# A change to a kernel

A Trainium2 kernel in raw Bass for eight cores. Each change is traced through the code before it is run; then its result is given, and at the end why.

## The inputs

From the reference program:

~~~python
kernel_name = 'mk_seq_preln_d1_jaxref_1024_17a599'
~~~

The reference program's inputs, by name, type and shape, before any split over the cores:

~~~text
L0_attn_x: float32 [8, 2048, 1024]
L0_attn_W_in: float32 [4096, 1024]
L0_attn_A_log: float32 [2048, 16]
L0_attn_W_B: float32 [16, 2048]
L0_attn_W_C: float32 [16, 2048]
L0_attn_W_dt: float32 [2048, 2048]
L0_attn_b_dt: float32 [2048]
L0_attn_D: float32 [2048]
L0_attn_output_gate: float32 [1]
L0_attn_W_out: float32 [1024, 2048]
L0_ffn_w_gate: float32 [4096, 1024]
L0_ffn_w_up: float32 [4096, 1024]
L0_ffn_w_down: float32 [1024, 4096]
~~~

## The kernel

This version passes the check below. Parts that the changes do not touch are left out, as marked.

~~~python
import contextlib
import numpy as np
import concourse.bass as bass
import concourse.mybir as mybir
from concourse.bass_utils import run_bass_kernel_spmd
F32 = mybir.dt.float32
F16 = mybir.dt.float16
BF16 = mybir.dt.bfloat16
FP8 = mybir.dt.float8e4
ALU = mybir.AluOpType
ACTF = mybir.ActivationFunctionType
AXX = mybir.AxisListType.X
L, D, E, N, II = 2048, 1024, 2048, 16, 4096
CH, NCH = 512, 4
EC, DC = E // 128, D // 128
SL = EC * N
END = NCH * SL
BEGIN, STOP = -80, END + 170
EPS = 1e-5
MAGIC = 12582912.0
MAGIC16 = 1536.0
CAP = 30.0
RA, RH, RC = 6, 6, 6
RF, RI = 5, 3
def spread(start, width, items):
    return [(start + i * width // len(items), it) for i, it in enumerate(items)]
def o_parts(p):
    return [(("o", p, h, d), s) for h in range(2) for d in range(2) for s in range(4)]
def gu_parts(p, halves):
    out = []
    for pairs in halves:
        for ic in range(8):
            for h in pairs:
                for kind in "gu":
                    out += [((kind, p, ic, 2 * h + i), 0) for i in range(2)]
    return out
def d_parts(p, h):
    return [(("d", p, h, d), s) for d in range(2) for s in range(8)]
def xz_parts(ch):
    return ([(("x", ch, c), 0) for c in range(EC)]
            + [(("z", ch, c), 0) for c in range(EC)])
def dt_parts(ch, c):
    return [(("dt", ch, c), s) for s in range(2)]
def stage_parts(ch):
# ... lines 45 to 55 left out
    for c in range(EC):
        ahead = ch * EC + c + 2
        items = dt_parts(ahead // EC, ahead % EC) if ahead < NCH * EC else []
        if ch == 0 and c % 2 == 1:
            items += [(("z", 0, j), 0) for j in (c, c + 1) if j < EC]
        rest = ffn[:nf[c]]
        ffn = ffn[nf[c]:]
        more = xz[:nx[c]]
        xz = xz[nx[c]:]
        if c == 13 and ch + 1 < NCH:
            more = more + [(("bc", ch + 1), s) for s in range(2)]
        if c == 14 and ch + 1 < NCH:
            more = more + [(("bt", ch + 1), 0)]
        out += spread(t0 + c * N, N, items + more + rest)
    return out
def first_parts():
    out = [(-50 + 2 * c, (("x", 0, c), 0)) for c in range(EC)]
    out += [(-18, (("bc", 0), 0)), (-17, (("bc", 0), 1)), (-15, (("bt", 0), 0))]
    for c in range(2):
        out += [(-13 + 2 * c + s, q) for s, q in enumerate(dt_parts(0, c))]
    return out + [(-8, (("z", 0, 0), 0))]
def last_parts():
    p = NCH - 1
    out = [(END + 8 + i + i // 8 * 6, q) for i, q in enumerate(o_parts(p))]
    out += [(END + 36 + i, q) for i, q in enumerate(gu_parts(p, [(0,), (1,)]))]
    out += [(END + 114 + i, q) for i, q in enumerate(d_parts(p, 0))]
    out += [(END + 136 + i, q) for i, q in enumerate(d_parts(p, 1))]
    return out
PARTS = first_parts()
# ... lines 85 to 90 left out
FIRST, FINAL = {}, {}
# ... lines 92 to 94 left out
PARTNER = {}
# ... lines 96 to 98 left out
while _i < len(_zg):
    a, b = _zg[_i], _zg[_i + 1] if _i + 1 < len(_zg) else None
    if b is not None and a[0] == b[0] and _at[b] - _at[a] <= 4:
        PARTNER[b] = a
        _i += 1
    _i += 1
BANKS = 3
BANK, BEFORE = {}, {}
EVICT = {}
SILU = {}
_free = [(-10**6, None)] * BANKS
_timed, _now = [], -10**6
for _t, (_key, _s) in PARTS:
    _t = _now = max(_t, _now)
    if _s == FIRST[_key]:
        _n = 2 if _key[0] in "od" else 1
        _order = sorted(range(BANKS), key=lambda b: _free[b][0])[:_n]
        _t = _now = max(_t, *(_free[b][0] + 1 for b in _order))
        BANK[_key] = _order
        BEFORE[_key] = [_free[b][1] for b in _order]
# ... lines 119 to 131 left out
PARTS = _timed
ORD = {part: i + 1 for i, (_, part) in enumerate(PARTS)}
SLOT = {part: t for t, part in PARTS}
def ends(key):
    return SLOT[key, FINAL[key]]
def part_value(key):
    return ORD[key, FINAL[key]]
AT = {e: {} for e in ("pe", "act", "dve", "pool", "sp")}
def put(engine, t, *what):
    AT[engine].setdefault(t, []).append(what)
for _t, (_key, _s) in PARTS:
    put("pe", _t, _key, _s)
ACT_ORD, DVE_ORD = {}, {}
# ... lines 145 to 150 left out
ZNUM = {k: n for n, k in enumerate(q[0] for _, q in PARTS if q[0][0] == "z")}
for _key in FINAL:
# ... lines 153 to 160 left out
    elif _key[0] == "bt":
        for q in range(4):
            _c0 = (_key[1] - 1) * SL + 15 * N if _key[1] else -12
            put("dve", max(_c0 + 4 * q + 4, _t + 1), "diag", _key[1], q)
            put("sp", max(_c0 + 4 * q + 5, _t + 1), "cload", _key[1], q)
    elif _key[0] == "u":
        put("dve", _t + 1, "peak", _key)
# ... lines 168 to 182 left out
for _p in range(NCH):
    _t1 = EVICT["u", _p, 7, 1][1]
    _t2 = EVICT["u", _p, 7, 3][1]
    for _h, _t in ((0, _t1), (1, max(_t2, _t1 + 4))):
        put("dve", _t + 2, "qscale", _p, _h)
        for i in range(2):
# ... lines 189 to 192 left out
XT = []
# ... lines 194 to 199 left out
for _p in range(NCH):
# ... lines 201 to 204 left out
    for _h in range(2):
        _d1 = EVICT["d", _p, 0, 1][1]
        _t = EVICT["u", _p, 7, 3][1] + 4 if _h == 0 else _d1 + 3
        if _p == 0:
            _t = max(_t, SL + 11 * N + 11)
        XT += [("d", 4 * _p + 2 * _h + i, _t + i, 0) for i in range(2)]
XUSE = {(k, tg): i for i, (k, tg, _, _) in enumerate(XT)}
for _k, _tg, _t, _t2 in XT:
    put("sp", _t, "xload", _k, _tg)
    if _k == "n":
        put("dve", _t2, "stat", "n", _tg)
        put("act", _t2 + 1, "rstd", "n", _tg)
        put("dve", _t2 + 1, "ln1", _tg)
        put("sp", _t2 + 2, "xnstore", _tg)
put("sp", BEGIN + 12, "xnturn", 0)
put("sp", -40, "xnturn", 1)
put("sp", 14 * N + 8, "xnturn", 2)
put("sp", SL + 14 * N + 8, "xnturn", 3)
PREP = []
for _i, (_pass, _m, _j) in enumerate([(a, m, j) for a in ("abs", "tern") for m in range(2)
                                      for j in range(32)]):
    PREP.append((_pass, _m, _j, 2 * _i))
for _i, (_pass, _m, _j) in enumerate([(a, 2, j) for a in ("abs", "tern")
                                      for j in range(32)]):
    PREP.append((_pass, _m, _j, SL + 5 * N + 2 + (_i * 96) // 64 + (6 if _i >= 32 else 0)))
NP0 = 128
for _i, (_pass, _m, _j, _t) in enumerate(PREP):
    put("sp", _t - (4 if _i < NP0 else 2), "pload", _i)
    put("act", _t, _pass, _i)
    if _pass == "abs" and _j == 31:
        put("dve", _t + 1 if _m == 2 else _t, "psum", _m)
    if _pass == "tern":
        put("dve", _t + 1, "tern", _i)
        put("sp", _t + 2, "pstore", _i)
NB = sorted([(t2, "n", tg) for k, tg, _, t2 in XT if k == "n"]
            + [(t, w[0], 4 * w[1] + w[2]) for t, ws in AT["dve"].items() for w in ws
               if w[0] == "ln2"])
NBUSE = {(k, i): n for n, (_, k, i) in enumerate(NB)}
NB_TERN = sum(t < PREP[NP0 + 32][3] for t, _, _ in NB)
assert all(t < PREP[NP0 + 32][3] or t > PREP[-1][3] + 2 for t, _, _ in NB)
LN = {w[1:]: n for n, w in enumerate(
    w for t in sorted(AT["dve"]) for w in AT["dve"][t] if w[0] == "stat")}
for _p in range(NCH):
    for _g in range(4):
        _t = (_p + 1) * SL + (6 if _g == 3 else _g + (3 if _p == 0 else -6))
        put("sp", _t, "yload", _p, _g)
for _k in range(NCH * EC):
    put("dve", _k * N + N + 3, "yev", _k)
    put("pool", _k * N + N + 3, "gate", _k)
    put("sp", _k * N + N + 4, "ystore", _k)
    put("sp", _k * N + N - 2, "zload", _k)
CASTS = ([("x", i) for i in range(4)] + [("dt", 0), ("z", 0), ("dt", 1), ("dt", 2),
         ("z", 1), ("dt", 3), ("dt", 4), ("z", 2), ("dt", 5), ("z", 3), ("dt", 6),
         ("dt", 7), ("o", 0), ("o", 1)])
CAST = {c: i for i, c in enumerate(CASTS)}
for _i in range(len(CASTS)):
    put("pool", BEGIN + _i if _i < 8 else 4 + 6 * (_i - 8), "cast", _i)
def tile_of(key, s):
    kind = key[0]
    if kind == "dt":
        return "F", ("wdt", key[1], key[2])
    if kind == "o":
        return "F", ("wo", key[1], key[2], key[3], s)
    if kind in "gu":
        h = key[3] // 2 if key[1] == NCH - 1 else 0
        return "F", ("w" + kind, key[1], h, key[2])
    if kind == "d":
        return "F", ("wd", key[1], key[2], key[3], s // 2)
    if kind in "xz":
        return "I", ("w" + kind, key[1], key[2])
    return None, None
RING = {"F": [], "I": []}
WIDX, NEED, DONE = {}, {}, {}
for _t, (_key, _s) in PARTS:
    _r, _w = tile_of(_key, _s)
    if _r:
        if _w not in WIDX:
            WIDX[_w] = len(RING[_r])
            RING[_r].append(_w)
            NEED[_w] = _t
        DONE[_w] = (_t, ORD[_key, _s])
for _r, _size, _lead in (("F", RF, 24), ("I", RI, 20)):
    for _i, _w in enumerate(RING[_r]):
        _t = max(NEED[_w] - _lead, BEGIN + 14)
        if _w[0:2] == ("wd", 0):
            _t = max(_t, PREP[-1][3] + 3)
        if _i >= _size:
            _t = max(_t, DONE[RING[_r][_i - _size]][0] + 1)
        assert _t < NEED[_w], (_w, _t, NEED[_w])
        put("sp", _t, "wload", _r, _i)
for _eng, _table in (("act", ACT_ORD), ("dve", DVE_ORD)):
    _n = 0
    for _t in sorted(AT[_eng]):
        for _w in AT[_eng][_t]:
            if _w[0] == "evict":
                _n += 2 if _w[1][0] in "od" else 1
                _table[_w[1]] = _n
def exp_value(tau):
    t = tau // 2 * 2 - 4
    return tau + 1 + min(max(t // 2, 0), (END - SL) // 2)
def u_value(j):
    return j + 1 + max(0, j - 2)
def y_value(q):
    return q + 1 + min(q + 3, END // 2)
def build_program():
    nc = bass.Bass("TRN2", target_bir_lowering=False)
    def given(name, shape):
        return nc.dram_tensor(name, shape, F32, kind="ExternalInput").ap()
    x_in = given("x", [L, D])
    w_in = given("w_in", [32 * 128, 1024])
    w_dt = given("w_dt", [16 * 128, 2048])
    w_out = given("w_out", [8 * 128, 2048])
    w_ffn = [given("w_g", [1024, 4096]), given("w_u", [1024, 4096]),
             given("w_d", [1024, 4096])]
    w_bc = given("w_bc", [128, EC * 32])
    a_log = given("a_log", [128, SL])
    b_dt = given("b_dt", [128, EC])
    d_vec = given("d_vec", [128, EC])
    gate = given("gate", [1])
    out = nc.dram_tensor("out", [L, D], F32, kind="ExternalOutput").ap()
    def kept(name, shape, dtype):
        return nc.dram_tensor(name, shape, dtype).ap()
    win_s = kept("win_s", [32 * 128, 1024], BF16)
    wdt_s = kept("wdt_s", [16 * 128, 2048], BF16)
    wout_s = kept("wout_s", [8 * 128, 2048], BF16)
    wq_s = [kept(f"wq{i}_s", [1024, 4096], FP8) for i in range(3)]
    xn_s = kept("xn_s", [NCH, DC, CH, 128], BF16)
    iq_s = kept("iq_s", [2 * NCH, DC, 256, 128], BF16)
    q2_s = kept("q2_s", [2 * NCH, 32, 256, 128], BF16)
    w_s = kept("w_s", [NCH * EC, 4, 128, 128], BF16)
    sz_s = kept("sz_s", [NCH * EC, 128, CH], BF16)
    yb_s = kept("yb_s", [NCH, EC, 128, CH], BF16)
    bc_s = kept("bc_s", [NCH, 32, CH], BF16)
    x1_s = kept("x1_s", [L, D], F32)
    base = contextlib.ExitStack()
    def keep(name, shape, dtype, **k):
        return base.enter_context(nc.sbuf_tensor(name, shape, dtype, **k))
    def region(rows):
        with contextlib.ExitStack() as es:
            return [es.enter_context(nc.sbuf_tensor(n, s, d, is_transpose_dest=t))
                    for n, s, d, t in rows]
    xnF = keep("xnF", [128, DC * CH], BF16, is_transpose_dest=True)
    xqF = keep("xqF", [128, DC * CH], BF16, is_transpose_dest=True)
    wT = [keep(f"wT{i}", [128, CH], BF16, is_transpose_dest=True) for i in range(3)]
    xs = keep("xs", [128, 2 * EC * CH], BF16)
    dtb = keep("dtb", [128, 3 * CH], BF16)
    wv = keep("wv", [128, CH], BF16)
    szb = keep("szb", [128, 2 * CH], BF16)
    szev = keep("szev", [128, 2 * CH], BF16)
    a_t = keep("a_t", [128, RA * CH], F32)
    H_t = keep("H_t", [128, RH * CH], F32)
    hc = keep("hc", [128, RC * CH], BF16)
    diag = keep("diag", [128, 4 * N * 128], BF16)
    Cb = keep("Cb", [128, N * CH], BF16)
    ysum = keep("ysum", [128, CH], F32)
    yb = keep("yb", [128, 2 * CH], BF16)
    xt = keep("xt", [128, 2 * D], F32)
    xc = keep("xc", [128, D], F32)
    nb = keep("nb", [128, 2 * D], BF16)
    wF = keep("wF", [128, RF * 2048], BF16)
    wI = keep("wI", [128, RI * 1024], BF16)
    spt = keep("spt", [128, CH], F32)
    A_all = keep("A_all", [128, SL], F32)
    h_state = keep("h_state", [128, SL], F32)
    wbc = keep("wbc", [128, EC * 32], BF16)
    BCsb = keep("BCsb", [32, CH], BF16)
    BT = keep("BT", [128, 4 * N], BF16)
    ident = keep("ident", [128, 128], BF16)
    ones = keep("ones", [128, 128], F32)
    D_all = keep("D_all", [128, EC], F32)
    bdt = keep("bdt", [128, EC], F32)
    bcap = keep("bcap", [128, EC], F32)
    cst = keep("cst", [128, 4], F32)
    cols = keep("cols", [128, 8], F32)
    gcol = keep("gcol", [128, 2], F32)
    acc = keep("acc", [128, 96], F32)
    asum = keep("asum", [128, 1], F32)
    st = keep("st", [128, 16], F32)
    lnc = keep("lnc", [128, 4], F32)
    sgam = keep("sgam", [128, 16], F32)
    suam = keep("suam", [128, 16], F32)
    beta = keep("beta", [128, 16], F32)
    qsc = keep("qsc", [128, 16], F32)
    pk = keep("pk", [128, 32], F32)
    pkm = keep("pkm", [128, 4], F32)
    (gu,) = region([("gu", [128, 4 * II], BF16, False)])
    (q2F,) = region([("q2F", [128, 4 * II], BF16, True)])
    (ybr,) = region([("ybr", [128, EC * CH], BF16, False)])
    pf0, p16a, p8a = region([("pf0", [128, 4 * 1024], F32, False),
                             ("p16a", [128, 2 * 1024], BF16, False),
                             ("p8a", [128, 4 * 1024], FP8, False)])
    u_ps = base.enter_context(nc.psum_tensor("u_ps", [128, 2048], F32))
    y_ps = base.enter_context(nc.psum_tensor("y_ps", [128, CH], F32))
    ps = [base.enter_context(nc.psum_tensor(f"ps{i}", [128, CH], F32))
          for i in range(BANKS)]
    sem = nc.alloc_semaphore
    def sems(name, n):
        return [sem(f"{name}{i}") for i in range(n)]
    s_con, s_aexp, s_ident, s_ready = (sem(n) for n in ("con", "aexp", "ident", "ready"))
    s_cast = sems("cast", len(CASTS))
    s_wbc = sem("wbc_in")
    s_scan, s_exp, s_hc, s_uy = (sem(n) for n in ("scan", "exp", "hc", "uy"))
    s_part, s_actev, s_dveev = sem("part"), sem("actev"), sem("dveev")
    s_soft, s_w, s_wst, s_wt = sem("soft"), sem("wmul"), sem("wst"), sems("wt", 3)
# ... lines 409 to 423 left out
    def blk(t, i, w=CH):
        return t[:, i * w:(i + 1) * w]
    def u_tile(tau):
        pair = u_ps[:, tau // 2 % 2 * 1024:tau // 2 % 2 * 1024 + 1024]
        return pair.rearrange("p (t n) -> p t n", n=2)[:, :, tau % 2]
    def slots(engine):
        for t in range(BEGIN, STOP):
            yield t, AT[engine].get(t, [])
    def pbuf(i):
        return blk(pf0, i % 4, 1024) if i < NP0 else blk(xt, (i - NP0) % 2, D)
    def p16buf(i):
        if i < NP0:
            return blk(p16a, i % 2, 1024)
        return blk(nb, i % 2, D)
    def p8buf(i):
        if i < NP0:
            return blk(p8a, i % 4, 1024)
        return xc[:, :].bitcast(FP8)[:, i % 4 * 1024:i % 4 * 1024 + 1024]
    def sync_program(sp):
# ... lines 443 to 447 left out
        def x_free(i):
            if i < 2:
                return
            kind, tg = XT[i - 2][0:2]
            if kind == "n":
                sp.wait_ge(s_ln1, tg + 1)
            elif kind == "o":
                sp.wait_ge(s_x1st[i % 2], 16 * (tg // 2 + 1))
                sp.wait_ge(s_ln2, tg + 1)
            else:
                sp.wait_ge(s_outst[i % 2], 16 * (tg // 2 + 1))
        def x_load(kind, tg):
            i = XUSE[kind, tg]
            x_free(i)
            rows = slice(tg * 128, tg * 128 + 128)
            if kind == "d":
                sp.wait_ge(s_x1st[i % 2], 16 * (tg // 2 + 1))
                if tg < 4:
                    sp.wait_ge(s_pact, len(PREP))
                    sp.wait_ge(s_pdve, 96)
            src = x1_s if kind == "d" else x_in
            sp.dma_start(out=blk(xt, i % 2, D), in_=src[rows, :]
                         ).then_inc(s_xl[i % 2], 16)
        def xn_store(tg):
            n = NBUSE["n", tg]
            sp.wait_ge(s_ln1, tg + 1)
            sp.dma_start(out=xn_s[tg // 4, :, tg % 4 * 128:tg % 4 * 128 + 128, :]
                         .rearrange("d t j -> t d j"),
                         in_=blk(nb, n % 2, D).rearrange("t (d j) -> t d j", j=128)
                         ).then_inc(s_nbst[n % 2], 16)
        def xn_turn(ch):
            for tg in (4 * ch + 2, 4 * ch + 3):
                n = NBUSE["n", tg]
                sp.wait_ge(s_nbst[n % 2], 16 * (n // 2 + 1))
            if ch > 1:
                sp.wait_ge(s_part, part_value(("z", ch - 1, EC - 1)))
            dst = xqF if ch == 0 else xnF
            sp.dma_start(out=dst[:, :], in_=xn_s[ch].rearrange("d t j -> (d t) j"),
                         transpose=True).then_inc(s_xnF, 16)
# ... lines 487 to 524 left out
        def w_store(key):
            k = key[1] * EC + key[2]
            sp.wait_ge(s_w, k + 1)
            sp.dma_start(out=w_s[k].rearrange("b d t -> d b t"),
                         in_=wv[:, :].rearrange("d (b t) -> d b t", b=4)
                         ).then_inc(s_wst, 16)
        def w_turn(key):
            k = key[1] * EC + key[2]
            sp.wait_ge(s_wst, 16 * (k + 1))
            if k >= 3:
                sp.wait_ge(s_uy, u_value((k - 3) * 8 + 7))
            sp.dma_start(out=wT[k % 3][:, :], in_=w_s[k].rearrange("b d t -> (b d) t"),
                         transpose=True).then_inc(s_wt[k % 3], 16)
        def z_store(key):
            k, n = key[1] * EC + key[2], ZNUM[key]
            sp.wait_ge(s_actev, ACT_ORD[key])
            sp.dma_start(out=sz_s[k], in_=blk(szev, n % 2)).then_inc(s_szst[n % 2], 16)
        def z_load(k):
            n = ZNUM["z", k // EC, k % EC]
            sp.wait_ge(s_szst[n % 2], 16 * (n // 2 + 1))
            if k >= 2:
                sp.wait_ge(s_yb, k - 1)
            sp.dma_start(out=blk(szb, k % 2), in_=sz_s[k]).then_inc(s_szl[k % 2], 16)
        def bc_store(ch):
            sp.wait_ge(s_actev, ACT_ORD["bc", ch])
            sp.dma_start(out=bc_s[ch], in_=BCsb[:, :]).then_inc(s_bcst, 16)
        def c_load(ch, q):
            sp.wait_ge(s_bcst, 16 * (ch + 1))
            if ch > 0:
                sp.wait_ge(s_hc, ch * SL - N + 4 * q + 4)
            sp.dma_start(out=Cb[:, 4 * q * CH:(4 * q + 4) * CH]
                         .rearrange("p (n t) -> p n t", n=4),
                         in_=bc_s[ch, N + 4 * q:N + 4 * q + 4, :].partition_broadcast(128)
                         ).then_inc(s_cb[q], 16)
        def y_store(k):
            sp.wait_ge(s_yb, k + 1)
            sp.dma_start(out=yb_s[k // EC, k % EC], in_=blk(yb, k % 2)
                         ).then_inc(s_ybst[k % 2], 16)
# ... lines 563 to 576 left out
        def x1_store(p, b):
            tg = 4 * p + b
            i = XUSE["o", tg]
            sp.wait_ge(s_dveev, DVE_ORD["o", p, b // 2, 1])
            sp.dma_start(out=x1_s[tg * 128:tg * 128 + 128, :], in_=blk(xt, i % 2, D)
                         ).then_inc(s_x1st[i % 2], 16)
        def iq_store(p, b):
            tg = 4 * p + b
            n = NBUSE["ln2", tg]
            sp.wait_ge(s_ln2, tg + 1)
            sp.dma_start(out=iq_s[tg // 2, :, b % 2 * 128:b % 2 * 128 + 128, :]
                         .rearrange("d t j -> t d j"),
                         in_=blk(nb, n % 2, D).rearrange("t (d j) -> t d j", j=128)
                         ).then_inc(s_nbst[n % 2], 16)
        def iq_turn(p, h):
            for b in (2 * h, 2 * h + 1):
                n = NBUSE["ln2", 4 * p + b]
                sp.wait_ge(s_nbst[n % 2], 16 * (n // 2 + 1))
            if h == 0:
                if p > 0:
                    sp.wait_ge(s_part, part_value(("u", p - 1, 7, 3)))
                else:
                    sp.wait_ge(s_part, part_value(("z", 0, EC - 1)))
            sp.dma_start(out=blk(xqF, h, 2048),
                         in_=iq_s[2 * p + h].rearrange("d t j -> (d t) j"),
                         transpose=True).then_inc(s_xqF, 16)
        def q2_store(p, b):
            sp.wait_ge(s_q2, 4 * p + b + 1)
            sp.dma_start(out=q2_s[2 * p + b // 2, :, b % 2 * 128:b % 2 * 128 + 128, :]
                         .rearrange("k t j -> t k j"),
                         in_=blk(gu, b, II).rearrange("t (k j) -> t k j", j=128)
                         ).then_inc(s_q2st[b // 2], 16)
        def q2_turn(p, h, half):
            sp.wait_ge(s_q2st[h], 32 * (p + 1))
            at = h * 8192 + half * 4096
            sp.dma_start(out=q2F[:, at:at + 4096],
                         in_=q2_s[2 * p + h, 16 * half:16 * half + 16]
                         .rearrange("k t j -> (k t) j"),
                         transpose=True).then_inc(s_q2F[h], 16)
        def out_store(p, b):
            tg = 4 * p + b
            i = XUSE["d", tg]
            sp.wait_ge(s_dveev, DVE_ORD["d", p, b // 2, 1])
            sp.dma_start(out=out[tg * 128:tg * 128 + 128, :], in_=blk(xt, i % 2, D)
                         ).then_inc(s_outst[i % 2], 16)
        def p_load(i):
            m, j = PREP[i][1:3]
            if i < NP0:
                if i >= 4:
                    sp.wait_ge(s_pact, i - 3)
                    if PREP[i - 4][0] == "tern":
                        sp.wait_ge(s_p16, i - 4 - 64 + 1)
                s = s_pl0[i % 4]
            else:
                n = i - NP0
                if n == 0:
                    sp.wait_ge(s_ln2, 4)
                    for s in s_x1st:
                        sp.wait_ge(s, 32)
                if n >= 2:
                    sp.wait_ge(s_pact, i - 1)
                    if PREP[i - 2][0] == "tern":
                        sp.wait_ge(s_p16, i - 2 - 96 + 1)
                s = s_pl1[n % 2]
            rows = slice(j // 4 * 128, j // 4 * 128 + 128)
            sp.dma_start(out=pbuf(i),
                         in_=w_ffn[m][rows, j % 4 * 1024:j % 4 * 1024 + 1024]
                         ).then_inc(s, 16)
        def p_store(i):
            m, j = PREP[i][1:3]
            v = i - 64 if i < NP0 else i - 96
            sp.wait_ge(s_pdve, v + 1)
            rows = slice(j // 4 * 128, j // 4 * 128 + 128)
            s = s_pst0 if i < NP0 else s_pst1
            sp.dma_start(out=wq_s[m][rows, j % 4 * 1024:j % 4 * 1024 + 1024],
                         in_=p8buf(i)).then_inc(s[i % 4], 16)
        for t, work in slots("sp"):
            for w in work:
                if w[0] == "wload":
                    w_load(*w[1:])
                elif w[0] == "xload":
                    x_load(*w[1:])
                elif w[0] == "xnstore":
                    xn_store(w[1])
                elif w[0] == "xnturn":
                    xn_turn(w[1])
                elif w[0] == "wstore":
                    w_store(w[1])
                elif w[0] == "wturn":
                    w_turn(w[1])
                elif w[0] == "zstore":
                    z_store(w[1])
                elif w[0] == "zload":
                    z_load(w[1])
                elif w[0] == "bcstore":
                    bc_store(w[1][1])
                elif w[0] == "cload":
                    c_load(*w[1:])
                elif w[0] == "ystore":
                    y_store(w[1])
                elif w[0] == "yload":
                    y_load(*w[1:])
                elif w[0] == "x1store":
                    x1_store(*w[1:])
                elif w[0] == "iqstore":
                    iq_store(*w[1:])
                elif w[0] == "iqturn":
                    iq_turn(*w[1:])
                elif w[0] == "q2store":
                    q2_store(*w[1:])
                elif w[0] == "q2turn":
                    q2_turn(*w[1:])
                elif w[0] == "outstore":
                    out_store(*w[1:])
                elif w[0] == "pload":
                    p_load(w[1])
                else:
                    p_store(w[1])
        for s in s_outst:
            sp.wait_ge(s, 16 * 8)
    def gpsimd_program(gp):
        gp.memset(ident[:, :], 1.0)
        gp.drain()
        gp.affine_select(ident[:, :], ident[:, :], [[-1, 128]], ALU.is_equal, 0.0,
                         base=0, channel_multiplier=1).then_inc(s_ident, 1)
        gp.dma_start(out=wbc[:, :], in_=w_bc[:, :]).then_inc(s_wbc, 16)
        def cast(i):
            kind, j = CASTS[i]
            if i >= 3:
                gp.wait_ge(s_cast[i - 3], 16)
            if kind in "xz":
                r = slice((j + (4 if kind == "z" else 0)) * 512,
                          (j + (4 if kind == "z" else 0)) * 512 + 512)
                dst, src = win_s, w_in
            elif kind == "dt":
                r, dst, src = slice(j * 256, j * 256 + 256), wdt_s, w_dt
            else:
                r, dst, src = slice(j * 512, j * 512 + 512), wout_s, w_out
            gp.dma_start(out=dst[r, :], in_=src[r, :]).then_inc(s_cast[i], 16)
        for t, work in slots("pool"):
            for w in work:
                if w[0] == "cast":
                    cast(w[1])
            if 0 <= t < END:
                if t % SL < N and t % 4 == 0:
                    gp.wait_ge(s_cb[t % SL // 4], 16 * (t // SL + 1))
                gp.wait_ge(s_scan, t + 1)
                gp.tensor_tensor(blk(hc, t % RC), blk(H_t, t % RH), blk(Cb, t % N),
                                 ALU.mult).then_inc(s_hc, 1)
            for w in work:
                if w[0] == "gate":
                    k = w[1]
                    gp.wait_ge(s_yev, k + 1)
                    gp.wait_ge(s_szl[k % 2], 16 * (k // 2 + 1))
                    if k >= 2:
                        gp.wait_ge(s_ybst[k % 2], 16 * (k // 2))
                    gp.tensor_tensor(blk(yb, k % 2), ysum[:, :], blk(szb, k % 2),
                                     ALU.mult).then_inc(s_yb, 1)
    def scalar_program(sc):
        sc.preload_act_table_set("natural_log_exp_and_others")
        sc.wait_ge(s_con, 64)
        sc.activation(A_all[:, :], A_all[:, :], ACTF.Exp).then_inc(s_aexp, 1)
        sc.activation(gcol[:, 0:1], gcol[:, 0:1], ACTF.Exp, scale=-1.0
                      ).then_inc(s_aexp, 1)
        sc.wait_ge(s_ready, 2)
        def carry(tau):
            sc.wait_ge(s_scan, tau + 2)
            if tau + 1 < END - SL:
                at = tau % SL
                r = tau % RH
                src = H_t[:, r * CH:(r + 2) * CH].rearrange("p (n t) -> p n t", n=2)
                sc.copy(h_state[:, at:at + 2], src[:, :, CH - 1]).then_inc(s_exp, 1)
        def decay(tau):
            k = tau // N
            if tau % N == 0:
                sc.wait_ge(s_dveev, DVE_ORD["dt", k // EC, k % EC])
            sc.activation(blk(a_t, tau % RA), blk(dtb, k % 3), ACTF.Exp,
                          scale=A_all[:, tau % SL:tau % SL + 1]).then_inc(s_exp, 1)
        def soft(step, key):
            k = key[1] * EC + key[2]
            c = key[2]
            if step == "relu":
                sc.wait_ge(s_part, part_value(key))
                if k > 0:
                    sc.wait_ge(s_w, k)
                sc.activation(spt[:, :], ps[BANK[key][0]][:, :], ACTF.Relu,
                              bias=bcap[:, c:c + 1], scale=-1.0).then_inc(s_soft, 1)
            elif step == "dexp":
                sc.wait_ge(s_soft, 3 * k + 1)
                sc.activation(spt[:, :], spt[:, :], ACTF.Exp, bias=cst[:, 0:1],
                              scale=-1.0).then_inc(s_soft, 1)
            else:
                sc.wait_ge(s_soft, 3 * k + 2)
                sc.activation(spt[:, :], spt[:, :], ACTF.Ln, bias=cst[:, 1:2]
                              ).then_inc(s_soft, 1)
        def evict(key):
            src = ps[BANK[key][0]]
            sc.wait_ge(s_part, part_value(key))
            if key[0] == "x":
                ch, c = key[1:]
                if ch >= 2 and c == 0:
                    sc.wait_ge(s_yev, (ch - 1) * EC - 1)
                if ch >= 2 and c == EC - 1:
                    sc.wait_ge(s_yev, (ch - 1) * EC)
                sc.copy(blk(xs, ch % 2 * EC + c), src[:, :]).then_inc(s_actev, 1)
            elif key[0] == "bc":
                if key[1] > 0:
                    sc.wait_ge(s_bcst, 16 * key[1])
                    sc.wait_ge(s_part, part_value(("bt", key[1] - 1)))
                sc.copy(BCsb[:, :], src[0:32, :]).then_inc(s_actev, 1)
            elif key[0] == "z":
                n = ZNUM[key]
                if n >= 2:
                    sc.wait_ge(s_szst[n % 2], 16 * (n // 2))
                sc.activation(blk(szev, n % 2), src[:, :], ACTF.Silu
                              ).then_inc(s_actev, 1)
            else:
                _, p, ic, b = key
                if ic == 0:
                    sc.wait_ge(s_ln2, 4 * p + b + 1)
                sc.activation(blk(gu, b * 8 + ic), src[:, :], ACTF.Silu,
                              scale=sgam[:, 4 * p + b:4 * p + b + 1]
                              ).then_inc(s_actev, 1)
        def rstd(kind, tg):
            n = LN[kind, tg]
            sc.wait_ge(s_var, n + 1)
            sc.activation(lnc[:, 1:2], lnc[:, 1:2], ACTF.Ln, bias=cst[:, 3:4]
                          ).then_inc(s_rstd, 1)
            sc.wait_ge(s_rstd, 2 * n + 1)
            sc.activation(lnc[:, 1:2], lnc[:, 1:2], ACTF.Exp, scale=-0.5
                          ).then_inc(s_rstd, 1)
        def tile_in(i):
            if i < NP0:
                sc.wait_ge(s_pl0[i % 4], 16 * (i // 4 + 1))
            else:
                sc.wait_ge(s_pl1[(i - NP0) % 2], 16 * ((i - NP0) // 2 + 1))
        def mean_pass(i):
            m, j = PREP[i][1:3]
            tile_in(i)
            sc.activation(pbuf(i), pbuf(i), ACTF.Abs,
                          accum_out=acc[:, m * 32 + j:m * 32 + j + 1]
                          ).then_inc(s_pact, 1)
        def value_pass(i):
            m = PREP[i][1]
            tile_in(i)
            sc.wait_ge(s_mcol, m + 1)
            sc.activation(pbuf(i), pbuf(i), ACTF.Identity, bias=cst[:, 2:3],
                          scale=cols[:, 2 * m + 1:2 * m + 2]).then_inc(s_pact, 1)
        for t, work in slots("act"):
            if t % 2 == 0:
                if 2 <= t <= END:
                    carry(t - 2)
                if 0 <= t + 4 < END:
                    decay(t + 4)
                    decay(t + 5)
            silu = [w for w in work if w[0] == "evict" and w[1][0] in "zg"]
            for w in work:
                if w[0] in ("relu", "dexp", "dln"):
# ... lines 835 to 849 left out
    def vector_program(ve):
# ... lines 851 to 865 left out
        def moments(kind, tg):
            i = XUSE[kind, tg]
            tile = blk(xt, i % 2, D)
            if kind == "n":
                ve.wait_ge(s_xl[i % 2], 16 * (i // 2 + 1))
            else:
                ve.wait_ge(s_dveev, DVE_ORD["o", tg // 4, tg % 4 // 2, 1])
            ve.bn_stats(st[:, 0:6], tile[:, 0:512])
            ve.bn_stats(st[:, 6:12], tile[:, 512:1024])
            ve.drain()
            ve.bn_aggr(lnc[:, 0:2], st[:, 0:12])
            ve.drain().then_inc(s_var, 1)
        def nb_free(n):
            if n >= 2:
                ve.wait_ge(s_nbst[n % 2], 16 * (n // 2))
        def ln1(tg):
            i, n = XUSE["n", tg], NBUSE["n", tg]
            tile = blk(xt, i % 2, D)
            nb_free(n)
            ve.wait_ge(s_rstd, 2 * LN["n", tg] + 2)
            ve.tensor_scalar(blk(nb, n % 2, D), tile, lnc[:, 0:1], lnc[:, 1:2],
                             ALU.subtract, ALU.mult).then_inc(s_ln1, 1)
        def ln2(p, b):
# ... lines 889 to 895 left out
            ve.drain()
            ve.tensor_reduce(lnc[:, 2:3], xc[:, :], AXX, ALU.max,
                             apply_absolute_value=True)
            ve.drain()
# ... lines 900 to 915 left out
        def evict(key):
            kind = key[0]
            src = ps[BANK[key][0]]
            if kind == "dt":
# ... lines 920 to 923 left out
                ve.scalar_tensor_tensor(blk(dtb, k % 3), src[:, :], bdt[:, c:c + 1],
                                        spt[:, :], ALU.add, ALU.max
                                        ).then_inc(s_dveev, 1)
                if k > 0:
# ... lines 928 to 938 left out
            elif kind == "ms":
                m = key[1]
                ve.tensor_scalar(cols[:, 2 * m:2 * m + 1], src[:, 0:1],
                                 1.0 / (D * II), 1e-5, ALU.mult, ALU.max
                                 ).then_inc(s_dveev, 1)
                ve.drain()
                ve.reciprocal(cols[:, 2 * m + 1:2 * m + 2], cols[:, 2 * m:2 * m + 1])
                ve.drain().then_inc(s_mcol, 1)
            elif kind == "u":
                _, p, ic, b = key
                tg = 4 * p + b
                s = blk(gu, b * 8 + ic)
                ve.wait_ge(s_actev, ACT_ORD["g", p, ic, b])
                ve.scalar_tensor_tensor(s, src[:, :], suam[:, tg:tg + 1], s,
                                        ALU.mult, ALU.mult).then_inc(s_dveev, 1)
            else:
                _, p, h, d = key
                for j in range(2):
                    tg = 4 * p + 2 * h + j
                    i = XUSE[kind, tg]
                    tile = xt[:, i % 2 * D + d * 512:i % 2 * D + d * 512 + 512]
                    col = gcol[:, 1:2] if kind == "o" else beta[:, tg:tg + 1]
                    if d == 0:
                        ve.wait_ge(s_xl[i % 2], 16 * (len(
                            [q for q in range(i + 1) if q % 2 == i % 2])))
                    ve.scalar_tensor_tensor(tile, ps[BANK[key][j]][:, :], col, tile,
                                            ALU.mult, ALU.add).then_inc(s_dveev, 1)
        def peak(key):
            _, p, ic, b = key
            ve.wait_ge(s_dveev, DVE_ORD[key])
            ve.tensor_reduce(pk[:, b * 8 + ic:b * 8 + ic + 1], blk(gu, b * 8 + ic), AXX,
                             ALU.max, apply_absolute_value=True).then_inc(s_peak, 1)
        def q_scale(p, h):
            g = slice(4 * p + 2 * h, 4 * p + 2 * h + 2)
            m = pkm[:, 0:2]
            ve.drain()
            ve.tensor_reduce(m, pk[:, h * 16:h * 16 + 16]
                             .rearrange("t (b o) -> t b o", b=2), AXX, ALU.max)
            ve.drain()
            ve.tensor_scalar_max(m, m, 1e-5)
            ve.drain()
            ve.tensor_scalar(beta[:, g], m, 1.0 / 127.0, cols[:, 4:5],
                             ALU.mult, ALU.mult)
            ve.reciprocal(qsc[:, g], m)
            ve.drain()
            ve.tensor_scalar_mul(qsc[:, g], qsc[:, g], 127.0)
            ve.drain().then_inc(s_qs, 1)
        def quantise(p, b):
            tg = 4 * p + b
            v = blk(gu, b, II)
            v16 = v.bitcast(F16)
            ve.tensor_scalar(v16, v, qsc[:, tg:tg + 1], MAGIC16, ALU.mult, ALU.add)
            ve.drain()
            ve.tensor_scalar_add(v, v16, -MAGIC16).then_inc(s_q2, 1)
        def diagonal(ch, q):
            ve.wait_ge(s_dveev, DVE_ORD["bt", ch])
            if ch == 0:
                ve.wait_ge(s_ident, 1)
            else:
                ve.wait_ge(s_uy, u_value((ch * SL - N + 4 * q + 2) // 2))
            for i in range(2):
                dst = diag[:, :].rearrange("t (b q j n) -> t b q j n", b=4, q=8, n=2)[
                    :, :, 2 * q + i, :, :]
                col = BT[:, :].rearrange("t (b q n) -> t b q n", b=4, n=2)[
                    :, :, 2 * q + i, :]
                for b in range(4):
                    o = ve.tensor_tensor(
                        dst[:, b, :, :], ident[:, :].unsqueeze(2).to_broadcast([128, 128, 2]),
                        col[:, b, :].unsqueeze(1).to_broadcast([128, 128, 2]), ALU.mult)
            ve.drain().then_inc(s_diag, 1)
        def mean_sum(m):
            ve.wait_ge(s_pact, 32 * (m + 1) if m < 2 else NP0 + 32)
            if m > 0:
                ve.wait_ge(s_mcol, m)
            ve.reduce_sum(asum[:, :], acc[:, 32 * m:32 * m + 32], AXX
                          ).then_inc(s_asum, 1)
        def ternary(i):
            v = i - 64 if i < NP0 else i - 96
            ve.wait_ge(s_pact, i + 1)
            if i >= NP0:
                for j, s in enumerate(s_nbst):
                    ve.wait_ge(s, 16 * ((NB_TERN + 1 - j) // 2))
                if v >= 68:
                    ve.wait_ge(s_pst1[i % 4], 16 * ((v - 64) // 4))
            elif v >= 4:
                ve.wait_ge(s_pst0[i % 4], 16 * (v // 4))
            ve.drain()
            ve.tensor_scalar(p16buf(i), pbuf(i), MAGIC, 1.0, ALU.subtract, ALU.min
                             ).then_inc(s_p16, 1)
            ve.drain()
            ve.tensor_scalar(p8buf(i), p16buf(i), -1.0, None, ALU.max, saturate=False
                             ).then_inc(s_pdve, 1)
        def y_evict(k):
            ve.wait_ge(s_uy, y_value(8 * k + 7))
            if k > 0:
                ve.wait_ge(s_yb, k)
            ve.scalar_tensor_tensor(ysum[:, :], blk(xs, k // EC % 2 * EC + k % EC),
                                    D_all[:, k % EC:k % EC + 1], y_ps[:, :],
                                    ALU.mult, ALU.add).then_inc(s_yev, 1)
        def scan(tau):
            if tau % 2 == 0:
                ve.wait_ge(s_uy, u_value(tau // 2))
                ve.wait_ge(s_exp, exp_value(tau + 1))
            at = tau % SL
            ve.tensor_tensor_scan(blk(H_t, tau % RH), blk(a_t, tau % RA), u_tile(tau),
                                  h_state[:, at:at + 1], ALU.mult, ALU.add
                                  ).then_inc(s_scan, 1)
        for t, work in slots("dve"):
            for w in work:
                if w[0] == "stat":
                    moments(*w[1:])
                elif w[0] == "ln1":
                    ln1(w[1])
                elif w[0] == "ln2":
                    ln2(*w[1:])
                elif w[0] == "evict":
                    evict(w[1])
                elif w[0] == "peak":
                    peak(w[1])
                elif w[0] == "qscale":
                    q_scale(*w[1:])
                elif w[0] == "q2":
                    quantise(*w[1:])
                elif w[0] == "diag":
                    diagonal(*w[1:])
                elif w[0] == "psum":
                    mean_sum(w[1])
                elif w[0] == "tern":
                    ternary(w[1])
                else:
                    y_evict(w[1])
            if 0 <= t < END:
                scan(t)
    def tensor_program(te):
        te.wait_ge(s_ident, 1)
        te.wait_ge(s_ready, 2)
        def bank_free(key):
            for before in BEFORE[key]:
                if before is not None:
                    if EVICT[before][0] == "act":
                        te.wait_ge(s_actev, ACT_ORD[before])
                    else:
                        te.wait_ge(s_dveev, DVE_ORD[before])
        def weights(key, s):
            ring, w = tile_of(key, s)
            i = WIDX[w]
            if ring == "F":
                te.wait_ge(s_wf[i % RF], 16 * (i // RF + 1))
                return blk(wF, i % RF, 2048)
            te.wait_ge(s_wi[i % RI], 16 * (i // RI + 1))
            return blk(wI, i % RI, 1024)
        def part(key, s):
            kind = key[0]
            if s == 0:
                bank_free(key)
            b0 = ps[BANK[key][0]]
            if kind == "dt":
                _, ch, c = key
                wt = weights(key, s)
                if c == 0 and s == 0:
                    te.wait_ge(s_actev, ACT_ORD["x", ch, EC - 1])
                for k in range(8 * s, 8 * s + 8):
                    m = te.matmul(b0[:, :], blk(wt, k, 128), blk(xs, ch % 2 * EC + k),
                                  start=(k == 0), stop=(k == EC - 1))
            elif kind in "xz":
                _, ch, c = key
                wt = weights(key, s)
                if kind == "x" and c == 0:
                    te.wait_ge(s_xnF, 16 * (ch + 1))
                src = xqF if ch == 0 else xnF
                for k in range(DC):
                    m = te.matmul(b0[:, :], blk(wt, k, 128), blk(src, k),
                                  start=(k == 0), stop=(k == DC - 1))
            elif kind == "bc":
                ch = key[1]
                if s == 0:
                    te.wait_ge(s_wbc, 16)
                    te.wait_ge(s_actev, ACT_ORD["x", ch, EC - 1])
                for k in range(8 * s, 8 * s + 8):
                    m = te.matmul(b0[0:32, :], blk(wbc, k, 32),
                                  blk(xs, ch % 2 * EC + k),
                                  start=(k == 0), stop=(k == EC - 1))
            elif kind == "bt":
                te.wait_ge(s_actev, ACT_ORD["bc", key[1]])
                for b in range(4):
                    m = te.matmul(b0[:, b * 32:b * 32 + 32], blk(BCsb, b, 128),
                                  ident[0:32, 0:32], start=True, stop=True)
            elif kind == "ms":
                te.wait_ge(s_asum, key[1] + 1)
                m = te.matmul(b0[:, 0:1], ones[:, :], asum[:, :], start=True, stop=True)
            elif kind in "gu":
                _, p, ic, b = key
                wt = weights(key, s).bitcast(FP8)
                if kind == "g" and ic == 0 and b % 2 == 0:
                    te.wait_ge(s_xqF, 16 * (2 * p + b // 2 + 1))
                for k in range(DC):
                    at = b // 2 * 2048 + k * 256 + b % 2 * 128
                    m = te.matmul(b0[:, :], xqF[:, at:at + 128], blk(wt, k),
                                  start=(k == 0), stop=(k == DC - 1))
            elif kind == "o":
                _, p, h, d = key
                wt = weights(key, s)
                if h == 0 and d == 0 and s == 0:
                    te.wait_ge(s_ybr, 64 * (p + 1))
                for k in range(4):
                    for j in range(2):
                        at = (4 * s + k) * CH + (2 * h + j) * 128
                        m = te.matmul(ps[BANK[key][j]][:, :], ybr[:, at:at + 128],
                                      blk(wt, k), start=(s == 0 and k == 0),
                                      stop=(s == 3 and k == 3))
            else:
                _, p, h, d = key
                wt = weights(key, s).bitcast(FP8)
                if d == 0 and s == 0:
                    te.wait_ge(s_q2F[h], 32 * (p + 1))
                for k in range(4):
                    for j in range(2):
                        at = h * 8192 + (4 * s + k) * 256 + j * 128
                        m = te.matmul(ps[BANK[key][j]][:, :], q2F[:, at:at + 128],
                                      blk(wt, s % 2 * 4 + k),
                                      start=(s == 0 and k == 0),
                                      stop=(s == 7 and k == 3))
            m.then_inc(s_part, 1)
        def y_pair(q):
            te.wait_ge(s_hc, 2 * q + 2)
            if q % 8 == 0 and q > 0:
                te.wait_ge(s_yev, q // 8)
            for tau in (2 * q, 2 * q + 1):
                m = te.matmul(y_ps[:, :], ident[:, :], blk(hc, tau % RC),
                              start=(tau % N == 0), stop=(tau % N == N - 1))
            m.then_inc(s_uy, 1)
        def u_pair(j):
            k = j // 8
            if j % 8 == 0:
                te.wait_ge(s_wt[k % 3], 16 * (k // 3 + 1))
            if k % EC == 0 and j % 2 == 0:
                te.wait_ge(s_diag, 4 * (k // EC) + j % 8 // 2 + 1)
            if j >= 2:
                te.wait_ge(s_scan, 2 * j - 2)
            for b in range(4):
                at = j % 2 * 1024 + b * 256
                dg = (b * 8 + j % 8) * 256
                m = te.matmul(u_ps[:, at:at + 256], blk(wT[k % 3], b, 128),
                              diag[:, dg:dg + 256], start=True, stop=True)
            m.then_inc(s_uy, 1)
        for t, work in slots("pe"):
            if t % 2 == 0:
                if 0 <= t - 4 < END:
                    y_pair((t - 4) // 2)
                if 0 <= t + 2 < END:
                    u_pair((t + 2) // 2)
            for key, s in work:
                part(key, s)
    with nc.Block() as block:
        block.sync(sync_program)
        block.gpsimd(gpsimd_program)
        block.scalar(scalar_program)
        block.vector(vector_program)
        block.tensor(tensor_program)
    return nc
def tiles(w, rows, cols):
    r, k = w.shape
    t = w.reshape(r // rows, rows, k // cols, cols // 128, 128)
    return np.ascontiguousarray(t.transpose(0, 2, 4, 3, 1)).reshape(-1, cols // 128 * rows)
def kernel(L0_attn_x, L0_attn_W_in, L0_attn_A_log, L0_attn_W_B, L0_attn_W_C,
           L0_attn_W_dt, L0_attn_b_dt, L0_attn_D, L0_attn_output_gate,
           L0_attn_W_out, L0_ffn_w_gate, L0_ffn_w_up, L0_ffn_w_down):
    def f(a):
        return np.asarray(a, dtype=np.float32)
    xs = np.ascontiguousarray(f(L0_attn_x))
    by_tile = lambda v: np.ascontiguousarray(
        f(v).reshape(EC, 128, -1).transpose(1, 0, 2).reshape(128, -1))
    bc = np.concatenate([f(L0_attn_W_B), f(L0_attn_W_C)], axis=0)
    weights = {
        "w_in": tiles(f(L0_attn_W_in), 128, 1024),
        "w_dt": tiles(f(L0_attn_W_dt), 128, 2048),
        "w_out": tiles(f(L0_attn_W_out), 512, 512),
        "w_g": tiles(f(L0_ffn_w_gate), 512, 1024),
        "w_u": tiles(f(L0_ffn_w_up), 512, 1024),
        "w_d": tiles(f(L0_ffn_w_down), 512, 1024),
        "w_bc": tiles(bc, 32, 2048),
        "a_log": by_tile(L0_attn_A_log),
        "b_dt": by_tile(L0_attn_b_dt),
        "d_vec": by_tile(L0_attn_D),
        "gate": np.ascontiguousarray(f(L0_attn_output_gate)),
    }
    nc = build_program()
    in_maps = []
    for b in range(8):
        m = {"x": np.ascontiguousarray(xs[b])}
        m.update(weights)
        in_maps.append(m)
    res = run_bass_kernel_spmd(nc, in_maps, core_ids=list(range(8)))
    return np.stack([np.asarray(r["out"], dtype=np.float32)
                     for r in res.results], axis=0)
~~~

## The check

Each version is built for the chip and then run in the instruction-level simulator with its race detector on. The run must end, and the outputs must be finite and agree with the reference within bounds. A version can fail by a data race, a semaphore race, a deadlock, NaN or inf, wrong values, a read of memory that it has not written, or a refusal by the build. The simulator fills memory that was never written with NaN and refuses most reads of bytes that still belong to an earlier tile.

## Change 1, to the kernel above

~~~diff
--- before.py
+++ after.py
@@ -303,9 +303,9 @@
     t = tau // 2 * 2 - 4
     return tau + 1 + min(max(t // 2, 0), (END - SL) // 2)
 def u_value(j):
-    return j + 1 + max(0, j - 2)
+    return j + 1 + max(0, j - 3)
 def y_value(q):
-    return q + 1 + min(q + 3, END // 2)
+    return q + 1 + min(q + 4, END // 2)
 def build_program():
     nc = bass.Bass("TRN2", target_bir_lowering=False)
     def given(name, shape):
@@ -1039,6 +1039,8 @@
             if tau % 2 == 0:
                 ve.wait_ge(s_uy, u_value(tau // 2))
                 ve.wait_ge(s_exp, exp_value(tau + 1))
+                if tau >= RH:
+                    ve.wait_ge(s_hc, tau - RH + 2)
             at = tau % SL
             ve.tensor_tensor_scan(blk(H_t, tau % RH), blk(a_t, tau % RA), u_tile(tau),
                                   h_state[:, at:at + 1], ALU.mult, ALU.add
@@ -1183,10 +1185,10 @@
             m.then_inc(s_uy, 1)
         for t, work in slots("pe"):
             if t % 2 == 0:
+                if 0 <= t + 2 < END:
+                    u_pair((t + 2) // 2)
                 if 0 <= t - 4 < END:
                     y_pair((t - 4) // 2)
-                if 0 <= t + 2 < END:
-                    u_pair((t + 2) // 2)
             for key, s in work:
                 part(key, s)
     with nc.Block() as block:
~~~

### Trace

1. The diff, hunk by hunk.
 - `u_value(j)`: `max(0, j - 2)` becomes `max(0, j - 3)`. It is a threshold on `s_uy`, used by `scan`, `diagonal` and `w_turn`.
 - `y_value(q)`: `q + 3` becomes `q + 4`. It is a threshold on `s_uy`, used in `y_evict`.
 - `scan`: even steps with `tau >= RH` gain `ve.wait_ge(s_hc, tau - RH + 2)`, which concerns the `H_t` ring of six.
 - Tensor loop: `u_pair((t + 2) // 2)` now precedes `y_pair((t - 4) // 2)`. The pairs touch `u_ps`, `y_ps`, `hc`, `wT` and `diag`.

2. Are the new thresholds the true counts? In slot t, j = (t+2)/2 and q = (t-4)/2 = j-3.
 - When `u_pair(j)` ends, j+1 u increments and y pairs 0..j-4 are counted, which is j+1+max(0, j-3).
 - When `y_pair(q)` ends, u pairs 0..q+3 are counted, which is q+4 capped at END//2 = 512.
 - Trips: u_value(3) = 4, u_value(20) = 21+17 = 38, u_value(511) = 512+508 = 1020. Also y_value(7) = 8+11 = 19, and y_value(511) = 512+512 = 1024, the total.
 - Only the tensor queue increments `s_uy`, and the Trainium skill's TensorE page has matmuls completing in program order. The numbers are exact.

3. Is `u_ps` still protected? `u_pair(j)` waits with `te.wait_ge(s_scan, 2 * j - 2)`, so scans through 2j-3 are done, the last readers of half j%2. For j = 3 that is scan 3, and half 1 was read by scans 2 and 3. The move does not alter this.

4. Is `H_t` still protected from scan overwriting what Pool reads? `scan(6)` writes slot 0, last read by the product of step 0.
 - The old order reached this through `y_pair(j-3)`, with its `te.wait_ge(s_hc, 2 * q + 2)`. That pair is no longer inside `u_value(j)`.
 - The new line waits `s_hc >= 2` at tau = 6, `>= 36` at 40 and `>= 1018` at 1022. Steps tau-6 and tau-5 are therefore complete, covering this scan and the odd one after it.
 - Pool alone increments `s_hc`, one per step. The Scalar reader `carry` is counted by the unchanged `exp_value`.

5. Does the added wait close a cycle? `scan(6)` needs products 0 and 1, which need scans 0 and 1. At tau = 24, `s_hc >= 20` needs product 19; Pool's gate for k = 0 follows that product and needs `s_yev >= 1`. That comes from `y_evict(0)` in vector slot 19, which needs `y_pair(7)` in PE slot 18. `u_pair(10)` ahead of it needs `s_scan >= 18`, already met by then. No cycle appears here.

6. Is the other ring, `hc`, still protected? Pool writes `blk(hc, t % RC)` after `gp.wait_ge(s_scan, t + 1)`, with `s_cb` on some steps. The reader is `y_pair`: `te.matmul(y_ps[:, :], ident[:, :], blk(hc, tau % RC), ...)`. Pool has no wait of its own on `s_uy`, so safety must arrive through the scan.
 - Old order: scan(6) waited for `s_uy` = 3+1+1 = 5, which included `y_pair(0)`, the reader of slots 0 and 1. Product 6 was then safe.
 - New order: scan(6) waits for 4, which is u pairs 0..3. `y_pair(0)` is issued after `u_pair(3)` and makes increment 5. Product 6 overwrites slot 0 with no wait for it.

7. Does the new `s_hc` wait supply that edge? It proves that Pool has written products 0 and 1, not that the tensor engine has read them. The edge runs from producer to scan, so it does not.

8. Middle and last trips. For t = 40, slot 4 is read by `y_pair(17)` (steps 34 and 35), increment 39, while scan(40) waits for 38. For t = 1022, slot 2 is read by `y_pair(508)` (steps 1016 and 1017), increment 1021, while scan(1022) waits for 1020.

9. Could another chain order them? `y_evict(1)` in vector slot 35 waits only through `y_pair(15)`, short of 17. A vector eviction waiting on `s_part` for a part issued after the y pair would order an isolated trip. Eviction placement is partly left out, but dt evictions come about once per sixteen steps, so they cannot cover every even step. `exp_value` leads through `carry` and `decay`, which show no wait on `s_uy`.

10. Remaining users: `w_turn` and `diagonal` protect what u pairs read, and the corrected `u_value` still counts those u pairs. `y_evict` uses the exact y count. These hold.

11. Weighing: counts, `H_t` and progress hold up. The `hc` ring loses its write-after-read edge, first at product 6 against `y_pair(0)` and then on most even steps. The detector should report unordered accesses before values are compared, so the forecast is a data race on `hc`.

Verdict before the run: it fails with a data race (chance of passing: 4 in 100).

### Result

The version failed with a data race.

~~~text
RaceCondition: Single-core race (core 0)
WRITE(hc) without proper synchronization with prior op READ(hc) which is PE instruction #213, but this WRITE is only synchronized with PE instructions through #212.
Prior Instruction I-14825 :  PE Matmult out=[dt.float32@y_ps_set:[[512, 128], [1, 512]]] in=[dt.bfloat16@hc_set:[[3072, 128], [1, 512]], dt.bfloat16@ident_set:[[128, 128], [1, 128]]] start_tensor_calc=True stop_tensor_calc=False tile_size=(128, 128) tile_position=(0, 0) 
Current Instruction I-2974 :  PL TensorTensor out=[dt.bfloat16@hc_set:[[3072, 128], [1, 512]]] in=[dt.float32@H_t_set:[[3072, 128], [1, 512]], dt.bfloat16@Cb_set+3072:[[8192, 128], [1, 512]]] op=AluOpType.mult  update:S[hc]++1
~~~

## Trying a fix

Step 6 found it: `Cb_set+3072` (6 * 512) marks Pool product 6, writing `hc` slot 0. PE #213 is `y_pair(0)`'s read, one past the synchronised #212. Pool needs the pair's own count, `y_value((t - RC) // 2)`, which keeps `u_value` and the new PE order.

~~~diff
--- before.py
+++ after.py
@@ -722,4 +722,6 @@
                     gp.wait_ge(s_cb[t % SL // 4], 16 * (t // SL + 1))
                 gp.wait_ge(s_scan, t + 1)
+                if t >= RC and t % 2 == 0:
+                    gp.wait_ge(s_uy, y_value((t - RC) // 2))
                 gp.tensor_tensor(blk(hc, t % RC), blk(H_t, t % RH), blk(Cb, t % N),
                                  ALU.mult).then_inc(s_hc, 1)
~~~

Product 6 waits for 0+1+4 = 5, the end of `y_pair(0)`; product 1022 waits for 509+512 = 1021. Each even wait also covers the next odd slot. The awaited pair stands in PE slot t-2, after a u pair that needs only scans through t-3, and the original scan implied the same y edge, so a cycle is unlikely. Left-out lines that leaned on the old order are the remaining risk. Chance of passing: 91 in 100.

The patched version passed the check.

The run confirms that the detector accepts the counted waits; the version was not run on a chip. The patch cures the fault by ordering each even product, and the odd one after it, behind the read. A `y_value` wait in `scan` would also serve, holding the scan too. The forecast's "needs only scans through t-3" is too narrow: when j % 8 is 0, `u_pair` also waits on `s_wt`, and some early pairs of each chunk wait on `s_diag`.

## Why change 1 failed

A writer that reuses a slot must be ordered after the slot's last reader. The rule comes from the code and the message. In the kernel before the change, y came first in the tensor loop, so the scan's wait on `s_uy` included the reading pair, and Pool inherited that order through `s_scan`. The architecture page of the Trainium skill calls unsynchronised concurrent access to the same memory a real hazard, so a chip could accumulate an overwritten product. How often it would do so is not run.

The trace in hindsight. Steps 6 and 7 decided it, and they hold: the reader was left outside the threshold, and step 7 rightly refused the `s_hc` wait as cover. The counts in step 8 recompute.

Step 5 tests tau = 24, whose product 19 stands before the gate; the first scan wait behind that gate is tau = 26, needing 22. The patched version, which keeps the scan wait, settles the deadlock doubt.

Step 9 rests partly on left-out eviction code, counts only the dt evictions although the vector `evict` also handles u, o and d parts, and skips the Scalar engine's `s_part` waits, which also reach scans through `s_exp`. So "most even steps" in step 11 is not run. It also leaves out odd products such as 7 on slot 1.

To carry over. When two producers on one queue that share a semaphore swap order and a threshold drops to match, list every ring that the old threshold protected indirectly, and check that each writer is still ordered after its reader, by a wait of its own or through other waits.
